# A change to a kernel

A Trainium2 kernel in raw Bass. Each change is traced through the code before it is run; then its result is given, and at the end why.

## The inputs

From the reference program:

~~~python
kernel_name = 'mk_decoder_preln_d1_seqx_r4_1e4f9d'
~~~

The reference program's inputs, by name, type and shape:

~~~text
x: float32 [2, 512, 1024]
ctx_4096: float32 [2, 1024, 1024]
L0_attn_q_codes: int32 [1024, 4096]
L0_attn_q_scales: float32 [8, 4096]
L0_attn_k_codes: int32 [1024, 1024]
L0_attn_k_scales: float32 [8, 1024]
L0_attn_v_codes: int32 [1024, 1024]
L0_attn_v_scales: float32 [8, 1024]
L0_attn_o_codes: int32 [4096, 1024]
L0_attn_o_scales: float32 [32, 1024]
L0_xattn_x1_scale: float32 [1]
L0_xattn_x1_zp: float32 [1]
L0_xattn_x2_scale: float32 [1]
L0_xattn_x2_zp: float32 [1]
L0_ffn_weight: float32 [1024, 1024]
~~~

## The kernel

This version passes the check below. Parts that the changes do not touch are left out, as marked.

~~~python
from contextlib import ExitStack
import numpy as np
import concourse.bass as bass
from concourse import mybir
ALU = mybir.AluOpType
ACT = mybir.ActivationFunctionType
AX_X = mybir.AxisListType.X
F32 = mybir.dt.float32
F16 = mybir.dt.float16
BF16 = mybir.dt.bfloat16
I32 = mybir.dt.int32
P = 128
B, S, D = 2, 512, 1024
NH, NKV, HD, GS = 32, 8, 128, 128
RF = NH // NKV
TT = B * S // P
TB = S // P
KB = D // P
CTX = 1024
NB = D // S
EPS = 1e-5
LN_AT_ONCE = 4
CODE_ZERO = 8.0
SOFT_SCALE = float(HD) ** -0.5
MASKED = -1e30
QMAX = 255.0
Q_MID = 128.0
ROUND = 1.5 * 2.0 ** 23
H_UP = 2.0 ** 10
W_UP = 2.0 ** 12
P_UP = 2.0 ** 15
O_UP = 2.0 ** 6
F_UP = 2.0 ** 14
PIECE = 512
CHUNK = 8 * PIECE
KV_CHUNKS = 4
KV_TILES = 8 * KV_CHUNKS
ROPE_KV = KV_TILES // 2
FIRST_PIECES = 8 * (KV_CHUNKS + 1)
N_PIECES = 8 * (KV_CHUNKS + 2 * NKV)
SLOTS = B * RF
N_SLOTS = NKV * SLOTS
O_LAG = TB + 1
SLOT_PIECES = {
# ... lines 45 to 51 left out
NEXT_FROM = 3
Q_AHEAD = 2
# ... lines 54 to 63 left out
def piece_at(what, last=False):
    return next(at for s in range(SLOTS) for at, w in slot_pieces(s, False, last) if w == what)
CTX_GROUPS = B * KB // 4
PER_BODY = 16
BODY_BASE = FIRST_PIECES - 2
START = ([("roots", 0), ("norm", 0), ("norm", 1), ("constants", 0), ("norm", 2), ("norm", 3)]
# ... lines 70 to 74 left out
SCORE_UNITS = [[(3, 0)], [(2, 0), (0, 384)], [(1, 0)]]
SCORE_AT = {3: 0, 2: 512, 0: 896, 1: 1024}
SCORE_COL = {3: 0, 2: 1, 0: 2, 1: 3}
PROB_UNITS = [[(0, 0)], [(1, 0), (3, 384)], [(2, 0)]]
PROB_AT = {0: 0, 1: 512, 3: 896, 2: 1024}
PROB_W = 1280
UNIT_AT = [0, 512, 1024]
UNIT_W = [512, 512, 256]
BY_ACT = (0, 2, 3, 4)
BY_DVE = (1, 5, 6, 7)
def build(nc, x_in, ctx_in, codes, scales, q_scales, q_scalars, ffn_w, rope_cos, rope_sin, ident_in, mask_in, out):
    with ExitStack() as ctx:
        def sb(name, shape, dt):
            return ctx.enter_context(nc.sbuf_tensor(name, shape, dt))
        def psum(name):
            return ctx.enter_context(nc.psum_tensor(name, [P, 2, 512], F32))
        def sem(name):
            return ctx.enter_context(nc.semaphore(name))
        x_acc = sb("x_acc", [P, TT, D], F32)
        hT = sb("hT", [P, 2, KB, TT * P], F16)
# ... lines 95 to 98 left out
        ao = sb("ao", [P, B, RF, 2, S], F16)
# ... lines 100 to 121 left out
        sums = sb("sums", [P, 8], F32)
        def words(t, pattern, rows):
            return t.rearrange(pattern).bitcast(F32).rearrange("p (r n) -> p r n", r=rows)
# ... lines 125 to 128 left out
        wf_raw, wf_sign = [hT32[:, r, :] for r in (0, 1, 5)], [hT32[:, r, :] for r in (2, 6)]
        wf_out, xn = hT32[:, 3:5, :], [prob[:, 0:D], hT32[:, 6, :]]
# ... lines 131 to 143 left out
        def bw_T(k0, k1, l):
            place, first = bw_place[k0 // 3]
            return place[:, k0 - first:k1 - first, l, :]
        BW_RUNS = [[(0, 3), (3, 4)], [(4, 6), (6, 8)]]
        def i2_tile(m):
            return i2_place[(m // 2) % 2][:, m // 4, m % 2, :]
        proj_ps, score_ps, probT_ps, out_ps = psum("proj_ps"), psum("score_ps"), psum("probT_ps"), psum("out_ps")
# ... lines 151 to 192 left out
        o_added = sem("o_added")
# ... lines 194 to 202 left out
        wf_abs = sem("wf_abs")
        wf_clipped = sem("wf_clipped")
        wf_diff = sem("wf_diff")
        wf_ready = sem("wf_ready")
        wf_turned = sem("wf_turned")
        wf_hi = sem("wf_hi")
        wf_split = sem("wf_split")
        x1_normed = sem("x1_normed")
# ... lines 211 to 229 left out
        def piece_region(what):
            kind, a, b = what
            return (w_a, (2 * a + b) * PIECE) if kind == "Q" else (w_b, (TB * a + b) * PIECE)
        def body_base(g):
            return g * PER_BODY + BODY_BASE
        def cut_index(g, what):
            return g * (TB * NB) + (8 * KV_CHUNKS + TB * what[1] + what[2])
        def q_free(g, i, what):
            return (g if i >= NEXT_FROM else g - 1) * (SLOTS * KB) + (RF + what[1] + 1) * KB
        def first_and_last(g):
            return isinstance(g, int) and g == 0, isinstance(g, int) and g == NKV - 1
        def each_group(eng, body):
            body(0)
            with eng.Fori(1, CTX_GROUPS + 1) as g:
                body(g, True)
            with eng.Fori(CTX_GROUPS + 1, NKV - 1) as g:
                body(g)
            body(NKV - 1)
        def ctx_half(g, i):
            q = (g - 1) * SLOTS + i
            dst = i2_place[i // 4][:, bass.ds(g - 1, 1), (i // 2) % 2, (i % 2) * S:(i % 2 + 1) * S]
            return q, dst.rearrange("p a n -> p (a n)")
        block = ctx.enter_context(nc.Block())
        @block.sync
        def _(sp):
            def load_piece(n, r):
                sp.dma_start(stage_c[:, r, :], codes[bass.ds(n, 1), :, :].rearrange("a p n -> (a p) n"))\
                    .then_inc(stage_landed[r], 16)
                sp.dma_start(stage_s[:, r, :],
                             scales[bass.ds(n, 1), :].broadcast_to([P, PIECE])).then_inc(stage_landed[r], 16)
            for t in range(TB):
                sp.dma_start(x_acc[:, t, :], x_rows[t]).then_inc(x_landed[t], 16)
            load_piece(0, 0)
            load_piece(1, 1)
            for t in range(TB, TT):
                sp.dma_start(x_acc[:, t, :], x_rows[t]).then_inc(x_landed[t], 16)
            with sp.Fori(1, N_PIECES // 2) as m:
                for r in range(2):
                    sp.wait_ge(piece_done, m * 2 + (r - 1))
                    load_piece(m * 2 + r, r)
            sp.wait_ge(q_done, KB * N_SLOTS)
            for t in range(KB):
                if t >= 3:
                    sp.wait_ge(wf_ready, t - 2)
                sp.dma_start(wf_raw[t % 3], wf_rows[t]).then_inc(wf_landed[t % 3], 16)
            for t in range(TT):
                sp.wait_ge(y_ready, 2 * t + 2)
                sp.dma_start(out_rows[t], x_acc[:, t, :]).then_inc(out_stored, 16)
            sp.wait_ge(out_stored, 16 * TT)
        @block.tensor
        def _(pe):
            def three_products(o, stat, mov, first, last):
                pe.matmul(o, stat(0), mov(0), start=first, stop=False)
                pe.matmul(o, stat(0), mov(1), start=False, stop=False)
                return pe.matmul(o, stat(1), mov(0), start=False, stop=last)
# ... lines 285 to 353 left out
            def scores(p, i, g, u):
                b, r = i // RF, (3 * i + u) % 2
                if u == 0:
                    pe.wait_ge(q_ready, p + 1)
                if not (isinstance(p, int) and 3 * p + u < 2):
                    pe.wait_ge(exp_done, p * 3 + (u - 1))
                for qb, off in SCORE_UNITS[u]:
                    w = (qb + 1) * P
                    o = score_ps[:, r, off:off + w]
                    q = [q_sb[:, l, qb * P:(qb + 1) * P] for l in range(2)]
                    k = [k_sb[:, bass.ds(g, 1), l, b * S:b * S + w].rearrange("p a t -> p (a t)") for l in range(2)]
                    pe.matmul(o, q[0], k[0], start=True, stop=False)
                    pe.matmul(score_ps[:, r, off + w - P:off + w], ident_b[:, :], mask_b[:, :],
                              start=False, stop=False)
                    pe.matmul(o, q[0], k[1], start=False, stop=False)
                    mm = pe.matmul(o, q[1], k[0], start=False, stop=True)
                mm.then_inc(s_done, 1)
            def turn(p, i, u):
# ... lines 372 to 380 left out
                mm.then_inc(t_done, 1)
            def weigh(p, i, g, r):
                b = i // RF
                pe.wait_ge(probT_ready, p * 3 + 3)
                order = [(0, 0, 0), (0, 0, 1)] + [(kb, l, m) for kb in range(1, TB) for l, m in ((0, 0), (0, 1), (1, 0))]
                for kb, l, m in order + [(0, 1, 0)]:
                    w = (TB - kb) * P
                    mm = pe.matmul(out_ps[:, r, kb * P:S],
                                   v_sb[:, bass.ds(g, 1), l, b * TB + kb, :].rearrange("p a d -> p (a d)"),
                                   probT[:, m, PROB_AT[kb]:PROB_AT[kb] + w],
                                   start=(kb, l, m) == (0, 0, 0), stop=(kb, l, m) == (0, 1, 0))
                mm.then_inc(pv_done, 1)
            def o_tile(g, i, k, r, heads):
                t = (2 * (i - O_LAG) + k) % 16
                b, nh, tb = t // 8, (t // 4) % 2, t % 4
                back = (i - O_LAG) // RF
                if k == 0 and 0 in heads:
                    pe.wait_ge(ao_ready, g * SLOTS + RF * (back + 1))
                    if b == 0:
                        lastg = isinstance(g, int) and (g if i >= O_LAG else g - 1) == NKV - 1
                        gb = g if i >= O_LAG else g - 1
                        pe.wait_ge(piece_done, body_base(gb) + (piece_at(("O", nh, RF - 1), lastg) + 1))
                for h in heads:
                    mm = three_products(out_ps[:, r, :], lambda l: ao[:, b, h, l, tb * P:(tb + 1) * P],
                                        lambda l: w_b[:, l, (nh * RF + h) * PIECE:(nh * RF + h + 1) * PIECE],
                                        h == 0, h == RF - 1)
                if RF - 1 in heads:
                    mm.then_inc(o_done, 1)
            def out_bank(i, use):
                return (3 * i + use) % 2
            def wait_out_bank(p, use):
                small = isinstance(p, int)
                if use == 0 and not (small and p < 2):
                    pe.wait_ge(ao_ready, min(p - 1, N_SLOTS) if small else p - 1)
                if use == 1 and not (small and p <= O_LAG):
                    pe.wait_ge(o_added, p * 2 + (-2 * O_LAG))
                if use == 2:
                    pe.wait_ge(o_added, p * 2 + (1 - 2 * O_LAG))
            def slot(g, i, after_o=lambda k: None):
                p = g * SLOTS + i
                known = isinstance(p, int)
                prev = (g, i - 1) if i else (g - 1, SLOTS - 1)
                ahead = (g, i + Q_AHEAD) if i < SLOTS - Q_AHEAD else (g + 1, i + Q_AHEAD - SLOTS)
                has_prev = not (known and (p == 0 or p > N_SLOTS))
                has_scores = not (known and p >= N_SLOTS)
                has_ahead = not (known and p >= N_SLOTS - Q_AHEAD)
                has_o = not (known and p < O_LAG)
                def next_blocks(*kbs):
                    if has_ahead:
                        for kb in kbs:
                            q_block(p + Q_AHEAD, ahead[1], ahead[0], kb)
                if has_prev:
                    turn(p - 1, prev[1], 0)
                    turn(p - 1, prev[1], 1)
                if has_scores:
                    scores(p, i, g, 0)
                    scores(p, i, g, 1)
                next_blocks(0, 1)
                if has_prev:
                    turn(p - 1, prev[1], 2)
                if known and p == N_SLOTS - 1:
                    column_sums()
                if has_o:
                    wait_out_bank(p, 0)
                    o_tile(g, i, 0, out_bank(i, 0), (0, 1))
                next_blocks(2, 3)
                if has_scores:
                    scores(p, i, g, 2)
                if has_o:
                    o_tile(g, i, 0, out_bank(i, 0), (2, 3))
                    after_o(0)
                next_blocks(4, 5)
                if has_prev:
                    wait_out_bank(p, 1)
                    weigh(p - 1, prev[1], prev[0], out_bank(i, 1))
                next_blocks(6, 7)
                if has_o:
                    wait_out_bank(p, 2)
                    o_tile(g, i, 1, out_bank(i, 2), range(RF))
                    after_o(1)
            def column_sums():
                pe.wait_ge(scal_ready, 1)
                pe.wait_ge(ctx_ready, 2 * B * KB)
                pe.wait_ge(q_summed, 4 * N_SLOTS)
                for b in range(B):
                    for h in range(NB):
                        if b:
                            pe.wait_ge(cc_ready, h + 1)
                        for k in range(KB):
                            mm = pe.matmul(proj_ps[:, h, :], ones_b[:, :], i2_tile(b * KB + k)[:, h * S:(h + 1) * S],
                                           start=(k == 0), stop=(k == KB - 1))
                        mm.then_inc(col_summed, 1)
            def turn_weights(t):
                pe.wait_ge(wf_ready, t + 1)
                banks = (score_ps, proj_ps)[t % 2]
                if t == 1:
                    pe.wait_ge(cc_ready, B * NB)
                if t >= 2:
                    pe.wait_ge(wf_split, 2 * t - 2)
                for u in range(2):
                    for k in range(4):
                        mm = pe.transpose(banks[:, u, k * P:(k + 1) * P],
                                          wf_out[:, t % 2, (4 * u + k) * P:(4 * u + k + 1) * P], ident[:, :])
                    mm.then_inc(wf_turned, 1)
            def turn_i1(t):
                pe.wait_ge(i1_ready, t + 1)
                if t >= 1:
                    pe.wait_ge(i1T_ready, t)
                i1_ps = probT_ps[:, 0, :].bitcast(BF16)
                for k in range(KB):
                    mm = pe.transpose(i1_ps[:, k * P:(k + 1) * P], i1[:, t % 2, k * P:(k + 1) * P], ident_b[:, :])
                mm.then_inc(i1_turned, 1)
            def cross(t):
                b = t // TB
                pe.wait_ge(i1T_ready, t + 1)
                if t == 0:
                    pe.wait_ge(wf_split, 2 * KB)
                for h in range(NB):
                    if t >= 1:
                        pe.wait_ge(x2_ready, 2 * t - 1 + h)
                    for k in range(KB):
                        mm = pe.matmul(score_ps[:, h, :], i1_T[:, t % 2, k, :],
                                       i2_tile(b * KB + k)[:, h * S:(h + 1) * S],
                                       start=(k == 0), stop=(k == KB - 1))
                    mm.then_inc(xat_done, 1)
            def turn_h3(t):
                pe.wait_ge(h3_ready, t + 1)
                for u in range(2):
                    if t == 0:
                        pe.wait_ge(o_added, 2 * N_SLOTS)
                    else:
                        pe.wait_ge(h3_split, 2 * t - 1 + u)
                    for k in range(4):
                        mm = pe.transpose(out_ps[:, u, k * P:(k + 1) * P],
                                          h3[t % 2][:, (4 * u + k) * P:(4 * u + k + 1) * P], ident[:, :])
                    mm.then_inc(h3_turned, 1)
            def dense(t):
                pe.wait_ge(h3_split, 2 * t + 2)
                for h in range(NB):
                    if t >= 1:
                        pe.wait_ge(y_ready, 2 * t - 1 + h)
                    for k in range(KB):
                        mm = three_products(proj_ps[:, h, :], lambda l: h3_T[:, t % 2, l, k, :],
                                            lambda l: bw_T(k, k + 1, l)[:, 0, h * S:(h + 1) * S], k == 0, k == KB - 1)
                    mm.then_inc(ffn_done, 1)
            for p in range(Q_AHEAD):
                for kb in range(KB):
                    q_block(p, p, 0, kb)
            def body(g, with_ctx=False):
                for i in range(SLOTS):
                    slot(g, i)
            each_group(pe, body)
            for i in range(O_LAG):
                if i == O_LAG - 1:
                    turn_i1(0)
                    cross(0)
                slot(NKV, i, lambda k: turn_weights(2 * i + k) if i < O_LAG - 1 else None)
            for t in range(TT):
                if t + 1 < TT:
                    turn_i1(t + 1)
                turn_h3(t)
                if t + 1 < TT:
                    cross(t + 1)
                dense(t)
        @block.scalar
        def _(act):
            act.dma_start(ident[:, :], ident_in).then_inc(const_landed, 16)
            act.dma_start(swapped[:, 0:P], mask_in).then_inc(const_landed, 16)
# ... lines 549 to 552 left out
            def next_roots(k):
                n_root[0] += 1
                act.wait_ge(var_ready, n_root[0])
                act.activation(root[:, 1, 0:k], root[:, 0, 0:k], ACT.Sqrt).then_inc(root_ready, 1)
            def piece(n, r, region, free=None):
                w, col = region
                act.wait_ge(piece_scaled, n + 1)
# ... lines 560 to 563 left out
            def swap(src, rope_n):
                if rope_n is not None:
                    act.wait_ge(rope_summed, rope_n)
                act.activation(swapped[0:64, :], src[64:128, :], ACT.Copy)
                act.activation(swapped[64:128, :], src[0:64, :], ACT.Copy).then_inc(proj_swapped, 1)
            def rope_part(n_rope, dst, free=None):
                act.wait_ge(rope_summed, n_rope + 1)
                if free is not None:
                    act.wait_ge(*free)
                act.activation(dst, rot[:, :], ACT.Copy).then_inc(rope_hi, 1)
            def h_part(t):
                for u in range(2):
                    act.wait_ge(h_turned, 2 * t + u + 1)
                    act.activation(hT[:, 0, 4 * u:4 * u + 4, t * P:(t + 1) * P],
                                   h_banks[t % 3][:, u, :].rearrange("p (k t) -> p k t", k=4), ACT.Copy, scale=H_UP)\
                        .then_inc(h_hi, 1)
            def kv_piece(m):
                c, j = divmod(m, 8)
                piece(m, m % 2, ((w_a, w_b)[c % 2], j * PIECE), (proj_done, 8 * (c - 1)) if c >= 2 else None)
# ... lines 583 to 607 left out
            def q_take(p, i, kb):
                act.wait_ge(q_done, p * KB + (kb + 1))
                if kb == 0:
                    act.wait_ge(q_scale_ready, p + 1)
                    act.wait_ge(proj_swapped, p + KV_TILES)
                    act.wait_ge(proj_read, p + KV_TILES)
                elif kb == 4:
                    act.wait_ge(q_added, p * 3 + 1)
                elif not (isinstance(p, int) and p == 0):
                    act.wait_ge(q_added, p * 3)
                act.activation(q_part[kb % 2] if kb else q_acc, proj_ps[:, kb % 2, :], ACT.Copy,
                               scale=q_scale_now[:, i % 2, kb:kb + 1]).then_inc(q_taken, 1)
            def q_swap(p):
                act.wait_ge(q_summed, p * 4 + 4)
                swap(q_acc, p + 16)
            def q_hi(p, first):
                rope_part(p + 16, q_sb[:, 0, :], None if first else (s_done, p * 3))
# ... lines 625 to 650 left out
            def slot(g, i, with_ctx=False):
                p = g * SLOTS + i
                known = isinstance(p, int)
                pi = (i - 1) % SLOTS
                first, last = first_and_last(g)
                has_prev = not (known and (p == 0 or p > N_SLOTS))
                has_scores = not (known and p >= N_SLOTS)
                has_next = not (known and p >= N_SLOTS - 1)
                has_ahead = not (known and p >= N_SLOTS - Q_AHEAD)
                def q_takes(*kbs):
                    if has_ahead:
                        for kb in kbs:
                            q_take(p + Q_AHEAD, (i + Q_AHEAD) % SLOTS, kb)
                if has_prev:
                    probT_part(p - 1, pi, 0)
                    probT_part(p - 1, pi, 1)
                if has_next:
                    q_swap(p + 1)
                if with_ctx:
                    q, _ = ctx_half(g, i)
                    tile = ctx_rows[bass.ds((g - 1) * 4 + i // 2, 1), :, (i % 2) * S:(i % 2 + 1) * S]
                    act.dma_start(ctx_raw[:, :], tile.rearrange("a p n -> (a p) n")).then_inc(ctx_landed, 16)
                if has_prev:
                    probT_part(p - 1, pi, 2)
                q_takes(0)
                if has_scores:
                    exps(p, i, 0)
                q_takes(2)
                if has_scores:
                    exps(p, i, 1)
                q_takes(3)
                if has_next:
                    q_hi(p + 1, False)
                if has_scores:
                    exps(p, i, 2)
                q_takes(4)
                if has_scores:
                    for at, what in slot_pieces(i, first, last):
                        if what[0] == "O":
                            cut_piece(g, at, what)
                if with_ctx:
                    act.wait_ge(ctx_landed, q * 16 + 16)
                    act.activation(ctx_raw[:, :], ctx_raw[:, :], ACT.Identity, scale=scal[:, 5:6],
                                   bias=scal[:, 3:4]).then_inc(ctx_scaled, 1)
                if not has_next and has_scores:
                    weight_sums(0)
                    weight_sums(1)
                if has_prev:
                    pb = pi // RF
                    act.wait_ge(pv_done, p)
                    if not (known and p - 1 < SLOTS):
                        act.wait_ge(o_done, g * 16 + (8 * pb - 8) if i else g * 16 - 12)
                    act.activation(ao[:, pb, pi % RF, 0, :], out_ps[:, (3 * i + 1) % 2, :], ACT.Copy,
                                   scale=O_UP / P_UP).then_inc(ao_hi, 1)
            for kb in BY_ACT:
                q_take(0, 0, kb)
            q_swap(0)
            q_hi(0, True)
            for kb in BY_ACT:
                q_take(1, 1, kb)
            def body(g, with_ctx=False):
                for i in range(SLOTS):
                    slot(g, i, with_ctx)
            def weight_sums(t):
                act.wait_ge(wf_landed[t % 3], 16 * (t // 3 + 1))
                if t >= 2:
                    act.wait_ge(wf_diff, t - 1)
                act.activation(wf_sign[t % 2], wf_raw[t % 3], ACT.Abs, accum_out=sums[:, t % 2:t % 2 + 1])\
                    .then_inc(own_act, 1)
                act.wait_ge(own_act, t + 1)
                act.activation(wf_sign[t % 2], wf_raw[t % 3], ACT.Sign).then_inc(wf_abs, 1)
            def weight_hi(t):
                for u in range(2):
                    act.wait_ge(wf_turned, 2 * t + u + 1)
                    for k0, k1 in BW_RUNS[u]:
                        a, b = (k0 - 4 * u) * P, (k1 - 4 * u) * P
                        ins = act.activation(bw_T(k0, k1, 0)[:, :, t * P:(t + 1) * P],
                                             (score_ps, proj_ps)[t % 2][:, u, a:b].rearrange("p (k t) -> p k t", t=P),
                                             ACT.Copy, scale=F_UP)
                    ins.then_inc(wf_hi, 1)
            def x1_scale(t):
                act.wait_ge(x1_normed, t + 1)
                act.activation(xn[t % 2], xn[t % 2], ACT.Identity, scale=scal[:, 4:5],
                               bias=scal[:, 1:2]).then_inc(x1_scaled, 1)
            def x1_sum(t):
                act.wait_ge(x1_shifted, t + 1)
                if t >= 2:
                    act.wait_ge(i1_turned, t - 1)
                act.activation(i1[:, t % 2, :], xn[t % 2], ACT.Identity, scale=1.0,
                               accum_out=sums[:, 4 + t % 2:5 + t % 2]).then_inc(i1_ready, 1)
            def i1_T_part(t):
                act.wait_ge(i1_turned, t + 1)
                act.activation(i1_T[:, t % 2, :, :].rearrange("p k t -> p (k t)"),
                               probT_ps[:, 0, :].bitcast(BF16), ACT.Copy).then_inc(i1T_ready, 1)
            def h3_part(t):
                for u in range(2):
                    act.wait_ge(h3_turned, 2 * t + u + 1)
                    act.activation(h3_T[:, t % 2, 0, 4 * u:4 * u + 4, :],
                                   out_ps[:, u, :].rearrange("p (k t) -> p k t", k=4), ACT.Copy, scale=H_UP)\
                        .then_inc(h3_hi, 1)
            each_group(act, body)
            for t in range(2, KB + 2):
                if t < KB:
                    weight_sums(t)
                if t == 2:
                    slot(NKV, 0)
                if t == KB:
                    next_roots(2)
                    x1_scale(0)
                    x1_scale(1)
                    x1_sum(0)
                    x1_sum(1)
                weight_hi(t - 2)
            i1_T_part(0)
            for t in range(TT):
                more = t + 2 < TT
                next_roots(2 if more else 1)
                if more:
                    x1_scale(t + 2)
                if t + 1 < TT:
                    i1_T_part(t + 1)
                h3_part(t)
                if more:
                    x1_sum(t + 2)
        @block.gpsimd
        def _(pool):
            def sine(n_rope, n):
                pool.wait_ge(proj_swapped, n + 1)
                pool.tensor_tensor(swapped[:, :], swapped[:, :], sin_t[:, :], ALU.mult).then_inc(sin_done, 1)
            def norm(qb):
                at, w, col = SCORE_AT[qb], (qb + 1) * P, SCORE_COL[qb]
                return pool.tensor_tensor(prob[:, at:at + w], prob[:, at:at + w],
                                          row_inv[:, col:col + 1].broadcast_to([P, w]), ALU.mult)
            pool.wait_ge(const_landed, 16 * 4)
            for n in range(16):
                sine(n, n)
            def q_lo(p):
                pool.wait_ge(rope_hi, p + 17)
                pool.tensor_tensor(q_sb[:, 1, :], rot[:, :], q_sb[:, 0, :], ALU.subtract).then_inc(q_ready, 1)
            def q_add(p, j):
                pool.wait_ge(q_taken, p * 4 + (j + 2))
                if j == 1:
                    pool.wait_ge(q_added, p * 3 + 1)
                else:
                    pool.wait_ge(q_summed, p * 4 + (1 if j == 0 else 2))
                pool.tensor_tensor(q_acc, q_acc, q_part[j % 2], ALU.add).then_inc(q_added, 1)
            for j in range(3):
                q_add(0, j)
            sine(16, KV_TILES)
            for j in range(3):
                q_add(1, j)
            q_lo(0)
            def body(g, with_ctx=False):
                for i in range(SLOTS):
                    p = g * SLOTS + i
                    has_ahead = not (isinstance(p, int) and p >= N_SLOTS - Q_AHEAD)
                    if not (isinstance(p, int) and p >= N_SLOTS - 1):
                        sine(p + 17, p + (KV_TILES + 1))
                    if has_ahead:
                        q_add(p + Q_AHEAD, 0)
                        q_add(p + Q_AHEAD, 1)
                    pool.wait_ge(inv_ready, p * 2 + 1)
                    for qb in (3, 2, 0):
                        norm(qb)
                    if has_ahead:
                        q_add(p + Q_AHEAD, 2)
                    pool.wait_ge(inv_ready, p * 2 + 2)
                    norm(1).then_inc(norm_done, 1)
                    if not (isinstance(p, int) and p >= N_SLOTS - 1):
                        q_lo(p + 1)
            each_group(pool, body)
            for t in range(KB + 1):
                if t < KB:
                    pool.wait_ge(wf_abs, t + 1)
                    pool.tensor_scalar(wf_raw[t % 3], wf_raw[t % 3], 1.0, -1.0, ALU.min, ALU.max)\
                        .then_inc(wf_clipped, 1)
                if t >= 1:
                    pool.wait_ge(wf_diff, t)
                    pool.tensor_tensor(wf_out[:, (t - 1) % 2, :], wf_out[:, (t - 1) % 2, :], wf_raw[(t - 1) % 3],
                                       ALU.add).then_inc(wf_ready, 1)
        @block.vector
        def _(dve):
            chain = [0]
            def then_own(ins):
                chain[0] += 1
                ins.then_inc(own, 1)
                dve.wait_ge(own, chain[0])
            n_root = [0]
            def row_stats(c, t):
                for h in range(NB):
                    ins = dve.bn_stats(stats[:, c, h, :], x_acc[:, t, h * S:(h + 1) * S])
                return ins
            def row_roots(k, last):
                then_own(last)
                for c in range(k):
                    ins = dve.bn_aggr(mean_var[:, c, :], stats[:, c, :, :])
                then_own(ins)
                dve.tensor_scalar(root[:, 0, 0:k], mean_var[:, 0:k, 1], EPS, None, ALU.add).then_inc(var_ready, 1)
                n_root[0] += 1
                dve.wait_ge(root_ready, n_root[0])
                then_own(dve.reciprocal(root[:, 2, 0:k], root[:, 1, 0:k]))
                then_own(dve.tensor_tensor(root[:, 3, 0:k], root[:, 2, 0:k], root[:, 0, 0:k], ALU.mult))
                then_own(dve.tensor_tensor(root[:, 3, 0:k], root[:, 3, 0:k], root[:, 2, 0:k], ALU.mult))
                then_own(dve.tensor_scalar(root[:, 3, 0:k], root[:, 3, 0:k], -0.5, 1.5, ALU.mult, ALU.add))
                then_own(dve.tensor_tensor(root[:, 3, 0:k], root[:, 3, 0:k], root[:, 2, 0:k], ALU.mult))
            def normalise(dst, t, c):
                return dve.tensor_scalar(dst, x_acc[:, t, :], mean_var[:, c, 0:1], root[:, 3, c:c + 1],
                                         ALU.subtract, ALU.mult)
# ... lines 859 to 864 left out
            def piece_scale(n, r):
                dve.wait_ge(stage_landed[r], (n - r) * 16 + 32)
                dve.scalar_tensor_tensor(stage_s[:, r, :], stage_c[:, r, :], -CODE_ZERO, stage_s[:, r, :],
                                         ALU.add, ALU.mult).then_inc(piece_scaled, 1)
            def piece_lo(n, r, region):
                w, col = region
                dve.wait_ge(piece_hi, n + 1)
                dve.scalar_tensor_tensor(w[:, 1, col:col + PIECE], stage_s[:, r, :], W_UP, w[:, 0, col:col + PIECE],
                                         ALU.mult, ALU.subtract).then_inc(piece_done, 1)
            def rope_cos(src):
                dve.tensor_tensor(rot[:, :], src, cos_t[:, :], ALU.mult).then_inc(proj_read, 1)
            def rope_sum(n, n_rope):
                dve.wait_ge(sin_done, n_rope + 1)
                dve.wait_ge(proj_read, n + 1)
                dve.tensor_tensor(rot[:, :], rot[:, :], swapped[:, :], ALU.add).then_inc(rope_summed, 1)
            def rope_lo(n_rope, hi, lo):
                dve.wait_ge(rope_hi, n_rope + 1)
                dve.tensor_tensor(lo, rot[:, :], hi, ALU.subtract).then_inc(proj_ready, 1)
            def q_scales_of(g, i):
                col = (i % RF) * KB
                dve.tensor_scalar(q_scale_now[:, i % 2, :],
                                  q_scale[:, bass.ds(g, 1), col:col + KB].rearrange("p a k -> p (a k)"),
                                  W_UP, None, ALU.mult).then_inc(q_scale_ready, 1)
            def kv_pieces(ms):
                for m in ms:
                    piece_scale(m, m % 2)
                for m in ms:
                    piece_lo(m, m % 2, ((w_a, w_b)[m // 8 % 2], m % 8 * PIECE))
# ... lines 893 to 909 left out
            def h_stats(first):
                for c in range(TB):
                    dve.wait_ge(x_landed[first + c], 16)
                    ins = row_stats(c, first + c)
                row_roots(TB, ins)
            def h_norm(t):
                if t >= TB:
                    dve.wait_ge(h_turned, 2 * (t - TB) + 2)
                normalise(hn[:, t % TB, :], t, t % TB).then_inc(norm_ready, 1)
# ... lines 919 to 925 left out
            def constants(_):
                dve.wait_ge(const_landed, 16 * 4)
                dve.tensor_copy(ident_b[:, :], ident[:, :])
                dve.tensor_copy(mask_b[:, :], swapped[:, 0:P])
# ... lines 930 to 956 left out
            def q_sum_block(p, i, kb):
# ... lines 958 to 965 left out
                dve.scalar_tensor_tensor(q_acc, proj_ps[:, kb % 2, :], q_scale_now[:, i % 2, kb:kb + 1], q_acc,
                                         ALU.mult, ALU.add).then_inc(q_summed, 1)
            def q_cos(p):
                dve.wait_ge(q_summed, p * 4 + 4)
                if isinstance(p, int) and p == 0:
                    dve.wait_ge(proj_ready, ROPE_KV)
                else:
                    dve.wait_ge(q_ready, p)
                rope_cos(q_acc)
            def q_sum(p):
                rope_sum(p + KV_TILES, p + 16)
            def probT_lo(p, i, u):
                at, w = UNIT_AT[u], UNIT_W[u]
                dve.wait_ge(probT_hi, p * 3 + (u + 1))
                dve.scalar_tensor_tensor(probT[:, 1, at:at + w], probT_ps[:, (3 * i + u) % 2, 0:w], P_UP,
                                         probT[:, 0, at:at + w], ALU.mult, ALU.subtract).then_inc(probT_ready, 1)
            def maxima(p, i, units):
                cols = []
                for u in units:
                    dve.wait_ge(s_done, p * 3 + (u + 1))
                    for qb, off in SCORE_UNITS[u]:
                        c = SCORE_COL[qb]
                        cols.append(c)
                        ins = dve.tensor_reduce(neg_max[:, c:c + 1], score_ps[:, (3 * i + u) % 2, off:off + (qb + 1) * P],
                                                AX_X, ALU.max)
                ins.then_inc(max_raw, 1)
                dve.wait_ge(max_raw, p * 2 + (1 if 0 in units else 2))
                lo, hi = min(cols), max(cols) + 1
                dve.tensor_scalar(neg_max[:, lo:hi], neg_max[:, lo:hi], -SOFT_SCALE, None, ALU.mult)\
                    .then_inc(max_ready, 1)
            def o_add(p, i, k):
                t = (2 * (i - O_LAG) + k) % 16
                tb, nh = TB * (t // 8) + t % 4, (t // 4) % 2
                dve.wait_ge(o_done, p * 2 + (k + 1 - 2 * O_LAG))
                xs = x_acc[:, tb, nh * S:(nh + 1) * S]
                dve.scalar_tensor_tensor(xs, out_ps[:, (3 * i + 2 * k) % 2, :], 1.0 / (O_UP * W_UP), xs,
                                         ALU.mult, ALU.add).then_inc(o_added, 1)
            def slot(g, i, after_o=lambda k: None, with_ctx=False):
                p = g * SLOTS + i
                known = isinstance(p, int)
                pi = (i - 1) % SLOTS
                first, last = first_and_last(g)
# ... lines 1008 to 1012 left out
                def q_sum_blocks(*kbs):
                    if has_ahead:
                        for kb in kbs:
                            q_sum_block(p + Q_AHEAD, (i + Q_AHEAD) % SLOTS, kb)
# ... lines 1017 to 1023 left out
                if has_prev:
                    probT_lo(p - 1, pi, 1)
                if has_scores:
                    maxima(p, i, (0, 1))
                if has_prev:
                    probT_lo(p - 1, pi, 2)
                q_sum_blocks(1)
                if not (known and p >= N_SLOTS - Q_AHEAD - 1):
                    q_scales_of(g if i < SLOTS - Q_AHEAD - 1 else g + 1, (i + Q_AHEAD + 1) % SLOTS)
                if has_next:
                    q_sum(p + 1)
                for n, r, what in to_cut:
                    piece_scale(n, r)
# ... lines 1037 to 1052 left out
                    q, dst = ctx_half(g, i)
                    dve.wait_ge(ctx_scaled, q + 1)
                    dve.tensor_scalar(ctx_raw[:, :], ctx_raw[:, :], 0.0, ROUND, ALU.max, ALU.add)\
                        .then_inc(ctx_shifted, 1)
                if known and p == N_SLOTS - 1:
                    weight_diff(0)
                    weight_diff(1)
                if has_prev:
                    dve.wait_ge(ao_hi, p)
                    dve.scalar_tensor_tensor(ao[:, pi // RF, pi % RF, 1, :], out_ps[:, (3 * i + 1) % 2, :],
                                             O_UP / P_UP, ao[:, pi // RF, pi % RF, 0, :],
                                             ALU.mult, ALU.subtract).then_inc(ao_ready, 1)
                if with_ctx:
                    dve.wait_ge(ctx_shifted, q + 1)
                    dve.tensor_scalar(dst, ctx_raw[:, :], ROUND + QMAX, ROUND + Q_MID, ALU.min, ALU.subtract)\
                        .then_inc(ctx_ready, 1)
# ... lines 1069 to 1080 left out
                q_sum_block(1, 1, kb)
            def body(g, with_ctx=False):
                for i in range(SLOTS):
                    slot(g, i, with_ctx=with_ctx)
            def weight_diff(t):
                col = t % 2
                if t >= 2:
                    dve.wait_ge(wf_turned, 2 * t - 2)
                dve.wait_ge(wf_abs, t + 1)
                then_own(dve.tensor_scalar(sums[:, 2 + col:3 + col], sums[:, col:col + 1], 1.0 / D, None, ALU.mult))
                dve.wait_ge(wf_clipped, t + 1)
                dve.scalar_tensor_tensor(wf_out[:, col, :], wf_sign[col], sums[:, 2 + col:3 + col], wf_raw[t % 3],
                                         ALU.mult, ALU.subtract).then_inc(wf_diff, 1)
            def weight_lo(t):
                for u in range(2):
                    dve.wait_ge(wf_hi, 2 * t + u + 1)
                    for k0, k1 in BW_RUNS[u]:
                        a, b = (k0 - 4 * u) * P, (k1 - 4 * u) * P
                        cols = slice(t * P, (t + 1) * P)
                        ins = dve.scalar_tensor_tensor(
                            bw_T(k0, k1, 1)[:, :, cols],
                            (score_ps, proj_ps)[t % 2][:, u, a:b].rearrange("p (k t) -> p k t", t=P), F_UP,
                            bw_T(k0, k1, 0)[:, :, cols], ALU.mult, ALU.subtract)
                    ins.then_inc(wf_split, 1)
            def column_part():
                for b in range(B):
                    for h in range(NB):
                        dve.wait_ge(col_summed, b * NB + h + 1)
                        dve.tensor_scalar(cc[:, b, h * S:(h + 1) * S], proj_ps[:, h, :], scal[:, 8:9], scal[:, 6:7],
                                          ALU.add, ALU.mult).then_inc(cc_ready, 1)
            def x1_norm(t, c):
                normalise(xn[t % 2], t, c).then_inc(x1_normed, 1)
            def x1_quant(t):
                dve.wait_ge(x1_scaled, t + 1)
                then_own(dve.tensor_scalar(xn[t % 2], xn[t % 2], 0.0, ROUND, ALU.max, ALU.add))
                dve.tensor_scalar(xn[t % 2], xn[t % 2], ROUND + QMAX, ROUND + Q_MID,
                                  ALU.min, ALU.subtract).then_inc(x1_shifted, 1)
            def x2_part(t):
                b = t // TB
                dve.wait_ge(i1_ready, t + 1)
                then_own(dve.tensor_tensor(sums[:, 6:7], sums[:, 4 + t % 2:5 + t % 2], scal[:, 7:8], ALU.mult))
                for h in range(NB):
                    dve.wait_ge(xat_done, 2 * t + h + 1)
                    y = (rot, swapped)[h][:, :]
                    dve.scalar_tensor_tensor(y, score_ps[:, h, :], sums[:, 6:7], cc[:, b, h * S:(h + 1) * S],
                                             ALU.add, ALU.add).then_inc(x2_ready, 1)
                dve.wait_ge(x2_ready, 2 * t + 2)
                for h in range(NB):
                    xs = x_acc[:, t, h * S:(h + 1) * S]
                    ins = dve.scalar_tensor_tensor(xs, (rot, swapped)[h][:, :], scal[:, 9:10], xs, ALU.mult, ALU.add)
                then_own(ins)
            def h3_norm(t):
                normalise(h3[t % 2], t, 0).then_inc(h3_ready, 1)
            def h3_lo(t):
                for u in range(2):
                    dve.wait_ge(h3_hi, 2 * t + u + 1)
                    dve.scalar_tensor_tensor(h3_T[:, t % 2, 1, 4 * u:4 * u + 4, :],
                                             out_ps[:, u, :].rearrange("p (k t) -> p k t", k=4), H_UP,
                                             h3_T[:, t % 2, 0, 4 * u:4 * u + 4, :],
                                             ALU.mult, ALU.subtract).then_inc(h3_split, 1)
            def y_part(t, h):
                dve.wait_ge(ffn_done, 2 * t + h + 1)
                xs = x_acc[:, t, h * S:(h + 1) * S]
                dve.scalar_tensor_tensor(xs, proj_ps[:, h, :], 1.0 / (H_UP * F_UP), xs, ALU.mult, ALU.add)\
                    .then_inc(y_ready, 1)
            each_group(dve, body)
            for i in range(O_LAG - 1):
                if i == O_LAG - 2:
                    row_stats(0, 0)
                    row_roots(2, row_stats(1, 1))
                    x1_norm(0, 0)
                    x1_norm(1, 1)
                    x1_quant(0)
                    x1_quant(1)
                slot(NKV, i, lambda k: (weight_lo(2 * i + k),
                                        weight_diff(2 * i + k + 2) if 2 * i + k + 2 < KB else None))
            x2_part(0)
            slot(NKV, O_LAG - 1)
            for t in range(TT):
                more = t + 2 < TT
                if t:
                    x2_part(t)
                last = row_stats(0, t)
                if more:
                    last = row_stats(1, t + 2)
                row_roots(2 if more else 1, last)
                h3_norm(t)
                if more:
                    x1_norm(t + 2, 1)
                if t:
# ... lines 1171 to 1178 left out
def _pairs_apart(w):
    r, n = w.shape
    return w.reshape(r, n // HD, HD // 2, 2).transpose(0, 1, 3, 2).reshape(r, n)
def _stream(q, k, v, o, rows):
    q, k = _pairs_apart(q), _pairs_apart(k)
    def heads(w, h, half):
        t = w[:, h * HD:(h + 1) * HD].reshape(KB, rows, HD)[half * 4:half * 4 + 4]
        return t.transpose(1, 0, 2).reshape(rows, PIECE)
# ... lines 1187 to 1209 left out
def kernel(**inputs):
# ... lines 1211 to 1233 left out
    args = [nc.dram_tensor(k, v.shape, mybir.dt.from_np(v.dtype), kind="ExternalInput").ap()
            for k, v in arrays.items()]
    out = nc.dram_tensor("out_0_dram", (B, S, D), F32, kind="ExternalOutput").ap()
# ... lines 1237 to 1240 left out
~~~

## The check

Each version is built for the chip and then run in the instruction-level simulator with its race detector on. The run must end, and the outputs must be finite and agree with the reference within bounds. A version can fail by a data race, a semaphore race, a deadlock, NaN or inf, wrong values, a read of memory that it has not written, or a refusal by the build. The simulator fills memory that was never written with NaN and refuses most reads of bytes that still belong to an earlier tile. The race detector takes semaphore waits and drains, with what follows from them, as order. Queue order serves between TensorE's matmuls and transposes, except in the row-tile case below; on another engine it does not order a compute instruction's write after an earlier compute instruction's read, whatever the distance. It also counts as data races, when nothing orders them, two engines on one PSUM bank and 32-partition quadrant, reads included; two matmuls from different row tiles of one tiling mode into one bank and quadrant; and two Pool instructions in which different Q7 cores both read or both write the same 16 partitions, the cores being counted from each operand's start partition. A wait on an engine's compute instruction covers its earlier compute instructions. Most reads of SBUF or PSUM bytes last written under another tensor's name are refused, padding included.

## Change 1, to the kernel above

~~~diff
--- before.py
+++ after.py
@@ -236,6 +236,10 @@
             return g * (TB * NB) + (8 * KV_CHUNKS + TB * what[1] + what[2])
         def q_free(g, i, what):
             return (g if i >= NEXT_FROM else g - 1) * (SLOTS * KB) + (RF + what[1] + 1) * KB
+        def out_bank(p, i, use):
+            if isinstance(p, int) and p > N_SLOTS:
+                return 1 - use // 2
+            return (3 * i + use) % 2
         def first_and_last(g):
             return isinstance(g, int) and g == 0, isinstance(g, int) and g == NKV - 1
         def each_group(eng, body):
@@ -406,16 +410,16 @@
                                         h == 0, h == RF - 1)
                 if RF - 1 in heads:
                     mm.then_inc(o_done, 1)
-            def out_bank(i, use):
-                return (3 * i + use) % 2
             def wait_out_bank(p, use):
                 small = isinstance(p, int)
-                if use == 0 and not (small and p < 2):
+                if small and p > N_SLOTS + 1:
+                    pe.wait_ge(o_added, p * 2 + (use // 2 - 1 - 2 * O_LAG))
+                elif use == 0 and not (small and p < 2):
                     pe.wait_ge(ao_ready, min(p - 1, N_SLOTS) if small else p - 1)
-                if use == 1 and not (small and p <= O_LAG):
+                elif use == 1 and not (small and p <= O_LAG):
                     pe.wait_ge(o_added, p * 2 + (-2 * O_LAG))
-                if use == 2:
-                    pe.wait_ge(o_added, p * 2 + (1 - 2 * O_LAG))
+                elif use == 2:
+                    pe.wait_ge(o_added, p * 2 + ((0 if small and p > N_SLOTS else 1) - 2 * O_LAG))
             def slot(g, i, after_o=lambda k: None):
                 p = g * SLOTS + i
                 known = isinstance(p, int)
@@ -442,21 +446,21 @@
                     column_sums()
                 if has_o:
                     wait_out_bank(p, 0)
-                    o_tile(g, i, 0, out_bank(i, 0), (0, 1))
+                    o_tile(g, i, 0, out_bank(p, i, 0), (0, 1))
                 next_blocks(2, 3)
                 if has_scores:
                     scores(p, i, g, 2)
                 if has_o:
-                    o_tile(g, i, 0, out_bank(i, 0), (2, 3))
+                    o_tile(g, i, 0, out_bank(p, i, 0), (2, 3))
                     after_o(0)
                 next_blocks(4, 5)
                 if has_prev:
                     wait_out_bank(p, 1)
-                    weigh(p - 1, prev[1], prev[0], out_bank(i, 1))
+                    weigh(p - 1, prev[1], prev[0], out_bank(p, i, 1))
                 next_blocks(6, 7)
                 if has_o:
                     wait_out_bank(p, 2)
-                    o_tile(g, i, 1, out_bank(i, 2), range(RF))
+                    o_tile(g, i, 1, out_bank(p, i, 2), range(RF))
                     after_o(1)
             def column_sums():
                 pe.wait_ge(scal_ready, 1)
@@ -530,16 +534,17 @@
                 for i in range(SLOTS):
                     slot(g, i)
             each_group(pe, body)
-            for i in range(O_LAG):
-                if i == O_LAG - 1:
-                    turn_i1(0)
-                    cross(0)
-                slot(NKV, i, lambda k: turn_weights(2 * i + k) if i < O_LAG - 1 else None)
+            for i in range(O_LAG - 1):
+                slot(NKV, i, lambda k: turn_weights(2 * i + k))
+            turn_i1(0)
+            slot(NKV, O_LAG - 1, lambda k: cross(0) if k == 0 else None)
             for t in range(TT):
                 if t + 1 < TT:
                     turn_i1(t + 1)
+                if t == 0:
+                    cross(1)
                 turn_h3(t)
-                if t + 1 < TT:
+                if 0 < t < TT - 1:
                     cross(t + 1)
                 dense(t)
         @block.scalar
@@ -692,15 +697,14 @@
                     act.wait_ge(ctx_landed, q * 16 + 16)
                     act.activation(ctx_raw[:, :], ctx_raw[:, :], ACT.Identity, scale=scal[:, 5:6],
                                    bias=scal[:, 3:4]).then_inc(ctx_scaled, 1)
-                if not has_next and has_scores:
-                    weight_sums(0)
-                    weight_sums(1)
+                if known and N_SLOTS - 2 <= p < N_SLOTS:
+                    weight_sums(p - (N_SLOTS - 2))
                 if has_prev:
                     pb = pi // RF
                     act.wait_ge(pv_done, p)
                     if not (known and p - 1 < SLOTS):
                         act.wait_ge(o_done, g * 16 + (8 * pb - 8) if i else g * 16 - 12)
-                    act.activation(ao[:, pb, pi % RF, 0, :], out_ps[:, (3 * i + 1) % 2, :], ACT.Copy,
+                    act.activation(ao[:, pb, pi % RF, 0, :], out_ps[:, out_bank(p, i, 1), :], ACT.Copy,
                                    scale=O_UP / P_UP).then_inc(ao_hi, 1)
             for kb in BY_ACT:
                 q_take(0, 0, kb)
@@ -749,25 +753,28 @@
                                    out_ps[:, u, :].rearrange("p (k t) -> p k t", k=4), ACT.Copy, scale=H_UP)\
                         .then_inc(h3_hi, 1)
             each_group(act, body)
-            for t in range(2, KB + 2):
-                if t < KB:
-                    weight_sums(t)
+            slot(NKV, 0)
+            for t in range(KB):
                 if t == 2:
-                    slot(NKV, 0)
-                if t == KB:
                     next_roots(2)
+                if t + 2 < KB:
+                    weight_sums(t + 2)
+                weight_hi(t)
+                if t == 2:
                     x1_scale(0)
+                if t == 4:
+                    x1_sum(0)
+                if t == 6:
                     x1_scale(1)
-                    x1_sum(0)
-                    x1_sum(1)
-                weight_hi(t - 2)
             i1_T_part(0)
+            x1_sum(1)
+            i1_T_part(1)
             for t in range(TT):
                 more = t + 2 < TT
                 next_roots(2 if more else 1)
                 if more:
                     x1_scale(t + 2)
-                if t + 1 < TT:
+                if 0 < t < TT - 1:
                     i1_T_part(t + 1)
                 h3_part(t)
                 if more:
@@ -819,15 +826,10 @@
                     if not (isinstance(p, int) and p >= N_SLOTS - 1):
                         q_lo(p + 1)
             each_group(pool, body)
-            for t in range(KB + 1):
-                if t < KB:
-                    pool.wait_ge(wf_abs, t + 1)
-                    pool.tensor_scalar(wf_raw[t % 3], wf_raw[t % 3], 1.0, -1.0, ALU.min, ALU.max)\
-                        .then_inc(wf_clipped, 1)
-                if t >= 1:
-                    pool.wait_ge(wf_diff, t)
-                    pool.tensor_tensor(wf_out[:, (t - 1) % 2, :], wf_out[:, (t - 1) % 2, :], wf_raw[(t - 1) % 3],
-                                       ALU.add).then_inc(wf_ready, 1)
+            for t in range(KB):
+                pool.wait_ge(wf_diff, t + 1)
+                pool.tensor_tensor(wf_out[:, t % 2, :], wf_out[:, t % 2, :], wf_raw[t % 3], ALU.add)\
+                    .then_inc(wf_ready, 1)
         @block.vector
         def _(dve):
             chain = [0]
@@ -998,7 +1000,7 @@
                 tb, nh = TB * (t // 8) + t % 4, (t // 4) % 2
                 dve.wait_ge(o_done, p * 2 + (k + 1 - 2 * O_LAG))
                 xs = x_acc[:, tb, nh * S:(nh + 1) * S]
-                dve.scalar_tensor_tensor(xs, out_ps[:, (3 * i + 2 * k) % 2, :], 1.0 / (O_UP * W_UP), xs,
+                dve.scalar_tensor_tensor(xs, out_ps[:, out_bank(p, i, 2 * k), :], 1.0 / (O_UP * W_UP), xs,
                                          ALU.mult, ALU.add).then_inc(o_added, 1)
             def slot(g, i, after_o=lambda k: None, with_ctx=False):
                 p = g * SLOTS + i
@@ -1027,6 +1029,8 @@
                     maxima(p, i, (0, 1))
                 if has_prev:
                     probT_lo(p - 1, pi, 2)
+                if known and p == N_SLOTS:
+                    weight_diff(1)
                 q_sum_blocks(1)
                 if not (known and p >= N_SLOTS - Q_AHEAD - 1):
                     q_scales_of(g if i < SLOTS - Q_AHEAD - 1 else g + 1, (i + Q_AHEAD + 1) % SLOTS)
@@ -1056,10 +1060,9 @@
                         .then_inc(ctx_shifted, 1)
                 if known and p == N_SLOTS - 1:
                     weight_diff(0)
-                    weight_diff(1)
                 if has_prev:
                     dve.wait_ge(ao_hi, p)
-                    dve.scalar_tensor_tensor(ao[:, pi // RF, pi % RF, 1, :], out_ps[:, (3 * i + 1) % 2, :],
+                    dve.scalar_tensor_tensor(ao[:, pi // RF, pi % RF, 1, :], out_ps[:, out_bank(p, i, 1), :],
                                              O_UP / P_UP, ao[:, pi // RF, pi % RF, 0, :],
                                              ALU.mult, ALU.subtract).then_inc(ao_ready, 1)
                 if with_ctx:
@@ -1084,11 +1087,12 @@
                     slot(g, i, with_ctx=with_ctx)
             def weight_diff(t):
                 col = t % 2
+                dve.wait_ge(wf_abs, t + 1)
+                dve.tensor_scalar(sums[:, 2 + col:3 + col], sums[:, col:col + 1], 1.0 / D, None, ALU.mult)
+                dve.tensor_scalar(wf_raw[t % 3], wf_raw[t % 3], 1.0, -1.0, ALU.min, ALU.max).then_inc(wf_clipped, 1)
+                dve.wait_ge(wf_clipped, t + 1)
                 if t >= 2:
                     dve.wait_ge(wf_turned, 2 * t - 2)
-                dve.wait_ge(wf_abs, t + 1)
-                then_own(dve.tensor_scalar(sums[:, 2 + col:3 + col], sums[:, col:col + 1], 1.0 / D, None, ALU.mult))
-                dve.wait_ge(wf_clipped, t + 1)
                 dve.scalar_tensor_tensor(wf_out[:, col, :], wf_sign[col], sums[:, 2 + col:3 + col], wf_raw[t % 3],
                                          ALU.mult, ALU.subtract).then_inc(wf_diff, 1)
             def weight_lo(t):
@@ -1145,23 +1149,26 @@
                     .then_inc(y_ready, 1)
             each_group(dve, body)
             for i in range(O_LAG - 1):
-                if i == O_LAG - 2:
+                if i == 1:
                     row_stats(0, 0)
                     row_roots(2, row_stats(1, 1))
                     x1_norm(0, 0)
+                if i == 2:
+                    x1_quant(0)
+                if i == 3:
+                    dve.wait_ge(wf_diff, KB)
                     x1_norm(1, 1)
-                    x1_quant(0)
-                    x1_quant(1)
                 slot(NKV, i, lambda k: (weight_lo(2 * i + k),
                                         weight_diff(2 * i + k + 2) if 2 * i + k + 2 < KB else None))
-            x2_part(0)
-            slot(NKV, O_LAG - 1)
+            x1_quant(1)
+            row_stats(1, 2)
+            slot(NKV, O_LAG - 1, lambda k: x2_part(0) if k == 0 else None)
             for t in range(TT):
                 more = t + 2 < TT
                 if t:
                     x2_part(t)
                 last = row_stats(0, t)
-                if more:
+                if more and t:
                     last = row_stats(1, t + 2)
                 row_roots(2 if more else 1, last)
                 h3_norm(t)
~~~

### Trace

1. Hunks in order.
 - `out_bank` becomes shared: past `N_SLOTS`, uses 0 and 1 take `out_ps` bank 1 and use 2 takes bank 0.
 - `wait_out_bank` gets new tail thresholds on `o_added`. PE `slot`, ACT `ao` and DVE `o_add`/`ao` use the new bank.
 - PE tail: `turn_i1(0)` precedes the last slot, `cross(0)` moves inside it, and `cross(1)` precedes `turn_h3(0)`.
 - ACT: `weight_sums(0)`/`(1)` run at p=62/63; `slot(NKV, 0)` precedes the weight loop; x1 work is spread over that loop; `i1_T_part(1)` is early.
 - Pool loses its clip of `wf_raw`; DVE `weight_diff` takes it.
 - DVE: `weight_diff(1)` moves to p=64; x1 work is spread over i=1..3; `row_stats(1, 2)` runs early; `x2_part(0)` moves into slot 68.

2. Constants: SLOTS = 8, N_SLOTS = 64, O_LAG = 5, KB = 8. The tail is p=64..68. After `o_add(p, k)`, `o_added` is 2(p-5)+k+1.

3. Do the banks agree between engines? At p=64 the old formula gives use 0 bank 0, use 1 bank 1, use 2 bank 0. For p=65..68, k=0 uses bank 1 and k=1 uses bank 0. DVE passes `2 * k` to the same function, and ACT passes use 1 only with `has_prev`, which is false past 64. A register p is not an int, so it keeps the old formula.

4. Is each bank free when rewritten?
 - p=65 use 0, bank 1, last held `weigh(63)`. The wait is `ao_ready` >= min(64, 64), which follows both ACT's and DVE's reads.
 - p=65 use 2, bank 0, last held `o_tile(64,1)`, added at 2·59+2 = 120. The wait is 130-10 = 120.
 - p=66 use 0 waits 132-11 = 121, which is `o_add(65,0)`; use 2 waits 122, which is `o_add(65,1)`.
 - p=68 waits 125 and 126, the adds of p=67. `turn_h3(0)` waits 128, after every add.
 All exact; DVE reads one bank while PE fills the other.

5. `weight_sums(0)` at p=62: could ACT wait for ever on `wf_landed[0]`? SP loads after `q_done` reaches 512. The last `q_block`, for p=63, is issued in PE slot 61, and ACT's `q_takes` for it are in ACT slot 61, ahead of the wait. `q_done` also shows that PE has finished its `hT` reads, so `wf_sign` at `hT32` rows 2 and 6 is free.

6. `weight_diff` without `then_own`: is `sums[:, 2 + col]` read stale? The `sums` scaling precedes the clip, and `dve.wait_ge(wf_clipped, t + 1)` waits on the clip, so it covers both. Rewriting that column at t follows the wait in `weight_diff(t-1)`, after the reader at t-2. The in-place clip follows `wf_abs` t+1, after both ACT reads. `wf_out[:, col]` is rewritten after `wf_turned` 2t-2, which is `turn_weights(t-2)`.

7. Pool dropped its `wf_abs` wait. `wf_diff` t+1 implies clip, abs and landing. SP reloads `wf_raw[t % 3]` after `wf_ready` t-2, which is the Pool add of t-3, itself after DVE's reads. ACT rewrites `wf_sign` after `wf_diff` t-1, which is `weight_diff(t-2)`.

8. Deadlock at p=64? PE: `o_tile(64,0)`, `turn_weights(0)` needing `wf_ready` 1 (from `weight_diff(0)` at p=63), `weigh(63)` needing `o_added` 118 and `probT_ready` 192. DVE issues `probT_lo(63,2)` before `weight_diff(1)`, and that needs only `wf_abs` 2 from ACT slot 63. ACT slot 64 ends on `pv_done` 64, then `weight_sums(2)` (`wf_diff` 1), then `weight_hi(0)`. DVE `weight_lo(0)` waits for that; ACT waits on nothing later of DVE. `weight_sums(3)` needs `wf_diff` 2, which is `weight_diff(1)`, already issued. `turn_weights(1)` needs `cc_ready` 4; the call of `column_part` is left out and unmoved.

9. Middle trips. ACT t=2: `next_roots(2)` meets DVE's `row_roots` at i=1, reached after `weight_lo(1)` and `weight_diff(3)`, for which ACT did t=1. Then `weight_sums(4)` (`wf_diff` 3), `weight_hi(2)`, `x1_scale(0)`; DVE did `x1_norm(0, 0)` before slot 65. ACT t=4: `x1_sum(0)` needs `x1_quant(0)`, at DVE i=2. ACT t=6: `x1_scale(1)` needs `x1_norm(1, 1)` at i=3, before `weight_lo(6)`. The chain advances in step.

10. Does `x1_norm(1, 1)` overwrite a live `wf_sign[1]`, both being `hT32[:, 6, :]`? The last `weight_diff(7)` is in slot 66 at k=1, and `dve.wait_ge(wf_diff, KB)` stands before the write. `xn[0]` lies in `prob`, whose last PE read is `turn(63)`; DVE's `probT_hi` waits in slot 64 follow it.

11. `row_stats(0, 0)` at i=1: rows 0 and 1 finish at p=63 (t=4, 5). DVE's wait on `wf_clipped` in slot 64 covers those adds. `row_stats(1, 2)`: row 2's second half is t=6, at p=64, covered by later `wf_clipped` waits. Its target `stats[:, 1]` was read by `bn_aggr`, followed by `then_own`. In the final loop at t=0, `last` is the later `row_stats(0, 0)`, so its wait covers both. `mean_var` and `root` for column 1 stay intact until `x1_norm(1, 1)` has read them, and `x1_quant(1)`'s `then_own` orders the next overwrite.

12. Slot 68: PE `cross(0)` needs `i1T_ready` 1 and `wf_split` 16, both produced by slot 67's work. `o_tile(68,1)` waits 126, reached before. DVE `x2_part(0)` waits `xat_done` 1 and 2 from `cross(0)`, and nothing in PE's slot 68 waits on `x2_ready`. The exact place of DVE's `after_o` is left out; either order relative to `o_add(68,1)` ends.

13. Final loop, t=0: PE `turn_i1(1)` needs `i1_ready` 2 (`x1_sum(1)`, after `x1_quant(1)`) and `i1T_ready` 1. `i1_T_part(1)` then feeds `cross(1)`, whose `x2_ready` 1 and 2 come from `x2_part(0)`. ACT then reaches `next_roots(2)`, matched by DVE's `row_roots`. At t=1, `cross(2)` follows `turn_h3(1)`; ACT parts 2..7 run at t=1..6, so none is lost or doubled. `i1_T_part(2)` rewrites slot 0 after `next_roots` at t=1, which follows `x2_part(1)` and so `cross(1)`.

14. `probT_ps` bank 0 for `turn_i1(0)`: PE's `weigh(63)` waited for `probT_ready` 192, after ACT's and DVE's reads. `score_ps` for `cross(0)`: `wf_split` 16 follows the last ACT and DVE reads.

15. Could the earlier write of `i1[:, 0]` reach bytes still in use? It now follows `wf_turned` 10, so only `o_tile(66,1)` is newly unordered with it. Of that tile's operands, `ao` for b=1 was already live after the old write; only the `w_b` half for nh=0 could matter. The place of `i1` is left out; no printed line puts it there.

16. The riskiest new access is `x1_norm(1, 1)` over `wf_sign[1]`, closed by `dve.wait_ge(wf_diff, KB)`; the bank reversal is closed by the exact `o_added` thresholds. No printed line leads to a fault. The remaining doubt is the unseen buffer layout, so a pass is forecast.

Verdict before the run: it passes the check (chance of passing: 80 in 100).

### Result

The version passed the check.

## Why change 1 passed

A near version failed with a data race:

~~~text
RaceCondition: Single-core race (core 0)
WRITE(hT) without proper synchronization with prior op READ(hT) which is DVE instruction #1860, but this WRITE is only synchronized with DVE instructions through #1859.
[cut]
~~~

From that version to this one:

~~~diff
--- before.py
+++ after.py
@@ -1157,4 +1157,5 @@
                     x1_quant(0)
                 if i == 3:
+                    dve.wait_ge(wf_diff, KB)
                     x1_norm(1, 1)
                 slot(NKV, i, lambda k: (weight_lo(2 * i + k),
~~~

The likeliest break was `x1_norm(1, 1)`. It writes `xn[1]`, which is `hT32[:, 6, :]`, the same bytes as `wf_sign[1]`. Its last reader is `weight_diff(7)`, issued in slot 66 at k=1 (2·2+1+2 = 7), whose final `scalar_tensor_tensor` reads `wf_sign[col]` and raises `wf_diff` to 8.

Both instructions are on DVE. The deciding rule comes from the check's statement: on engines other than TensorE, queue order does not order a write after an earlier read. `dve.wait_ge(wf_diff, KB)`, with KB = 8, waits for exactly that reader.

The near version differs only by lacking this line, and it fails on a WRITE to `hT` after a READ by DVE #1860, with DVE order reaching #1859 only. The message does not name the source lines. The likely pair is `x1_norm(1, 1)` against the last instruction of `weight_diff(7)`. #1859 is then likely the clip of `wf_raw`, which `dve.wait_ge(wf_clipped, t + 1)` already covers.

In the kernel before the change, `row_roots(2, row_stats(1, 1))` stood before `x1_norm(1, 1)` at `i == O_LAG - 2`, with only `x1_norm(0, 0)` between them, and its `then_own` waits covered the read. Moving `row_roots` to `i == 1` removed that cover. The effect on a chip was not run.

The trace in hindsight. The forecast was right. Step 10 decided it: it named the overlap of `hT32[:, 6, :]`, the last reader `weight_diff(7)` in slot 66 at k=1, and the closing wait. The near run confirms that this wait is needed.

Step 12 is false in "both produced by slot 67's work". `wf_split` 16 does come from `weight_lo(7)` in slot 67, but `i1T_ready` 1 needs `i1_turned` 1 from `turn_i1(0)`, which PE issues after slot 67 and before slot 68. The order still ends.

Step 15 is too narrow in "only `o_tile(66,1)` is newly unordered". The old write of `i1[:, 0]` came after `weight_hi(5)`, that is after `wf_turned` 12, so the transposes of `turn_weights(5)` are newly unordered with it too.

The bank thresholds 120, 121, 122, 125, 126 and 128 recount correctly.

Steps 8, 12 and 15 touched left-out lines: the `column_part` call, DVE's `after_o` place and where `i1` lies. The result settles these doubts for the simulator.

To carry over. When a block containing semaphore waits moves earlier on VectorE, list the later writes it covered. For each buffer that shares bytes with another name, find the last reader on the same engine and the wait that now covers it.
